# A change to a kernel

A Trainium2 kernel in Tile for eight cores. Each change is traced through the code before it is run; then its result is given, and at the end why.

## The inputs

From the reference program:

~~~python
kernel_name = 'mk_flamingo_gated_d1_seqx_r8_0825c8'
~~~

The reference program's inputs, by name, type and shape, before any split over the cores:

~~~text
x: bfloat16 [16, 64, 256]
ctx_1024: bfloat16 [16, 64, 128]
g_xattn: bfloat16 [1]
g_ffn: bfloat16 [1]
L0_xattn_Wq: bfloat16 [256, 2048]
L0_xattn_Wk: bfloat16 [128, 2048]
L0_xattn_Wv: bfloat16 [128, 2048]
L0_xattn_Wo: bfloat16 [2048, 256]
L0_xattn_gq: bfloat16 [128]
L0_xattn_gk: bfloat16 [128]
L0_ffn_ln1_w: bfloat16 [256]
L0_ffn_ln2_w: bfloat16 [256]
L0_ffn_wq: bfloat16 [256, 2048]
L0_ffn_wk: bfloat16 [256, 2048]
L0_ffn_wv: bfloat16 [256, 2048]
L0_ffn_wo: bfloat16 [2048, 256]
L0_ffn_gate_w: bfloat16 [16, 256]
L0_ffn_eg_w: bfloat16 [16, 176, 256]
L0_ffn_eu_w: bfloat16 [16, 176, 256]
L0_ffn_ed_w: bfloat16 [16, 256, 176]
L0_ffn_sg_w: bfloat16 [352, 256]
L0_ffn_su_w: bfloat16 [352, 256]
L0_ffn_sd_w: bfloat16 [256, 352]
~~~

## The kernel

This version passes the check below.

~~~python
import ml_dtypes
import numpy as np
import concourse.bass as bass
from concourse import mybir
from concourse.libnrt import PhysicalAddress, get_dma_mask_from_physical, logical_to_physical_core_id
BF = mybir.dt.bfloat16
F32 = mybir.dt.float32
ACT = mybir.ActivationFunctionType
ALU = mybir.AluOpType
AX = mybir.AxisListType
ET = mybir.EngineType
R8 = ("core_a", "core_b", "hbm")
def input_shard_spec():
    return {
        "x": (R8, None, None),
        "ctx_1024": (R8, None, None),
        "L0_ffn_eg_w": (R8, None, None),
        "L0_ffn_eu_w": (R8, None, None),
        "L0_ffn_ed_w": (R8, None, None),
    }
def kernel(tc, ins, outs):
    nc = tc.nc
    with (
        tc.sbuf_pool(name="w", bufs=1) as W,
        tc.sbuf_pool(name="a", bufs=1) as A,
        tc.sbuf_pool(name="d", bufs=5) as D,
        tc.sbuf_pool(name="m", bufs=5) as M,
        tc.psum_pool(name="pp", bufs=5) as PP,
        tc.psum_pool(name="ps", bufs=2) as PS,
        tc.psum_pool(name="po", bufs=1) as PO,
        tc.manual_schedule(engines={ET.PE, ET.SP, ET.Activation, ET.DVE, ET.Pool}),
    ):
        body(tc, nc, ins, outs, W, A, D, M, PP, PS, PO)
def body(tc, nc, ins, outs, W, A, D, M, PP, PS, PO):
    out = outs[0]
    groups = [list(range(8))]
    GR = [(0, 4), (4, 8), (8, 12), (12, 16)]
    gqn = A.tile([2, 128], BF, name="gqn")
    nc.gpsimd.dma_start(out=gqn[0:1, :], in_=ins["L0_xattn_gq"].rearrange("(o p) -> o p", o=1))
    nc.gpsimd.dma_start(out=gqn[1:2, :], in_=ins["L0_xattn_gk"].rearrange("(o p) -> o p", o=1))
    ident = A.tile([128, 128], BF, name="ident")
    nc.gpsimd.memset(ident[:], 0.0)
    nc.gpsimd.affine_select(out=ident[:], in_=ident[:], pattern=[[-1, 128]], compare_op=ALU.not_equal,
                            fill=1.0, base=0, channel_multiplier=1)
    gg = A.tile([128, 2], BF, name="gg")
    nc.gpsimd.dma_start(out=gg[:, 0:1], in_=ins["g_xattn"].rearrange("(o p) -> o p", o=1).broadcast_to([128, 1]))
    nc.gpsimd.dma_start(out=gg[:, 1:2], in_=ins["g_ffn"].rearrange("(o p) -> o p", o=1).broadcast_to([128, 1]))
    ones = A.tile([128, 64], BF, name="ones")
    nc.vector.memset(ones[:], 1.0)
    eps = A.tile([128, 4], F32, name="eps")
    for i, v in enumerate((1e-5, 1e-11, 128e-5, 1e-6)):
        nc.vector.memset(eps[:, i:i + 1], v)
    nc.scalar.preload_act_table_set("natural_log_exp_and_others")
    ctx = A.tile([128, 128], BF, name="ctx")
    nc.sync.dma_start(out=ctx[:], in_=ins["ctx_1024"].rearrange("b s c -> (b s) c"))
    xt = A.tile([128, 256], BF, name="xt")
    nc.sync.dma_start(out=xt[:], in_=ins["x"].rearrange("b s c -> (b s) c"))
    def ld_n(name, parts, kk):
        w = 2048 // parts
        v = ins[name].rearrange("(k p) n -> p k n", p=128)
        ts = [W.tile([128, kk, w], BF, name=f"{name}_{i}") for i in range(parts)]
        return ts, lambda i: nc.sync.dma_start(out=ts[i][:], in_=v[:, :, i * w:(i + 1) * w])
    def load_n(name, parts, kk):
        ts, ld = ld_n(name, parts, kk)
        for i in range(parts):
            ld(i)
        return ts
    def load_o(name):
        ts = [W.tile([128, 8, 256], BF, name=f"{name}_{i}") for i in range(2)]
        v = ins[name].rearrange("(h p) n -> p h n", p=128)
        return ts, [lambda i=i: nc.sync.dma_start(out=ts[i][:], in_=v[:, i * 8:(i + 1) * 8, :]) for i in range(2)]
    Wk, ld_Wk = ld_n("L0_xattn_Wk", 4, 1)
    Wq, ld_Wq = ld_n("L0_xattn_Wq", 4, 2)
    ld_Wk(0)
    ld_Wk(1)
    ld_Wq(0)
    ld_Wk(2)
    ld_Wq(1)
    ld_Wk(3)
    ld_Wq(2)
    ld_Wq(3)
    Wv = load_n("L0_xattn_Wv", 2, 1)
    Wo, ld_Wo = load_o("L0_xattn_Wo")
    wo, ld_wo = load_o("L0_ffn_wo")
    parn = A.tile([4, 128], BF, name="parn")
    gate = A.tile([16, 256], BF, name="gate")
    mf = np.where(np.tril(np.ones((64, 64))) > 0, 0.0, -1e9).astype(ml_dtypes.bfloat16)
    mtab = nc.inline_tensor(np.concatenate([mf, mf], 0))
    mask = A.tile([128, 64], BF, name="mask")
    egn = W.tile([128, 2, 3, 256], BF, name="egn")
    edn = W.tile([128, 2, 384], BF, name="edn")
    pid = nc.sync.partition_id()
    eg = ("L0_ffn_eg_w", "L0_ffn_eu_w")
    sg = ("L0_ffn_sg_w", "L0_ffn_su_w")
    edv = ins["L0_ffn_ed_w"].rearrange("e (k p) i -> p e k i", p=128)
    wq, wk = ([W.tile([128, 2, 1024], BF, name=f"{nm}{i}") for i in range(2)] for nm in ("wq", "wk"))
    def ld_qk(t, nm, i):
        return nc.sync.dma_start(out=t[i][:], in_=ins[nm].rearrange("(k p) n -> p k n", p=128)[:, :, i * 1024:(i + 1) * 1024])
    def ld_eg(m):
        nc.sync.dma_start(out=egn[:, m, 0:2, :], in_=ins[eg[m]][:, 0:128, :].rearrange("e p d -> p e d"))
    def ld_eg2(m):
        for x in range(2):
            nc.sync.dma_start(out=egn[x * 64:x * 64 + 48, m, 2, :], in_=ins[eg[m]][x, 128:176, :])
            nc.sync.dma_start(out=egn[x * 64 + 48:x * 64 + 64, m, 2, :], in_=ins[sg[m]][bass.ds(pid * 32 + x * 16, 16), :])
    def ld_ed(x):
        nc.sync.dma_start(out=edn[:, :, x * 128:(x + 1) * 128], in_=edv[:, x, :, 0:128])
        nc.sync.dma_start(out=edn[:, :, 256 + x * 64:256 + x * 64 + 48], in_=edv[:, x, :, 128:176])
        nc.sync.dma_start(out=edn[:, :, 256 + x * 64 + 48:256 + x * 64 + 64],
                          in_=ins["L0_ffn_sd_w"][:, bass.ds(pid * 32 + x * 16, 16)].rearrange("(k p) i -> p k i", p=128))
    ld_Wo[0]()
    ld_eg(0)
    ld_eg(1)
    ld_Wo[1]()
    ld_eg2(0)
    ld_qk(wq, "L0_ffn_wq", 0)
    ld_eg2(1)
    ld_qk(wk, "L0_ffn_wk", 0)
    ld_ed(0)
    nc.sync.dma_start(out=parn[0:2, :], in_=ins["L0_ffn_ln1_w"].rearrange("(k p) -> k p", p=128))
    nc.sync.dma_start(out=parn[2:4, :], in_=ins["L0_ffn_ln2_w"].rearrange("(k p) -> k p", p=128))
    ld_qk(wq, "L0_ffn_wq", 1)
    ld_ed(1)
    nc.sync.dma_start(out=mask[:], in_=mtab[:, :])
    last_qk = ld_qk(wk, "L0_ffn_wk", 1)
    nc.sync.dma_start(out=gate[:], in_=ins["L0_ffn_gate_w"][:, :])
    wv = load_n("L0_ffn_wv", 2, 2)
    sgn = W.tile([96, 2, 256], BF, name="sgn")
    nc.sync.dma_start(out=sgn[:, 0, :], in_=ins["L0_ffn_sg_w"][256:352, :])
    nc.sync.dma_start(out=sgn[:, 1, :], in_=ins["L0_ffn_su_w"][256:352, :])
    sdn = W.tile([128, 2, 96], BF, name="sdn")
    nc.sync.dma_start(out=sdn[:], in_=ins["L0_ffn_sd_w"][:, 256:352].rearrange("(k p) i -> p k i", p=128))
    ld_wo[0]()
    ld_wo[1]()
    tg = A.tile([128, 2], F32, name="tg")
    t_e = A.tile([128, 2], F32, name="t_e")
    t_s = A.tile([128, 2], F32, name="t_s")
    def tanh_abs():
        nc.gpsimd.tensor_scalar(out=t_s[:], in0=gg[:], scalar1=0.0, scalar2=2.0, op0=ALU.is_ge, op1=ALU.mult)
        nc.gpsimd.tensor_scalar(out=t_s[:], in0=t_s[:], scalar1=-1.0, scalar2=None, op0=ALU.add)
        nc.gpsimd.tensor_mul(t_e[:], gg[:], t_s[:])
    def tanh_exp():
        nc.scalar.activation(t_e[:], t_e[:], ACT.Exp, scale=-2.0)
    def tanh_dve(i):
        if i == 0:
            nc.vector.tensor_scalar(out=tg[:], in0=t_e[:], scalar1=1.0, scalar2=None, op0=ALU.add)
        else:
            nc.vector.reciprocal(tg[:], tg[:])
    def tanh_pool():
        nc.gpsimd.tensor_scalar(out=t_e[:], in0=t_e[:], scalar1=-1.0, scalar2=1.0, op0=ALU.mult, op1=ALU.add)
        nc.gpsimd.tensor_mul(t_e[:], t_e[:], t_s[:])
        nc.gpsimd.tensor_mul(tg[:], tg[:], t_e[:])
    def tp_tile(n, w):
        t = PS.tile([128, n * w], BF, name="tp", tag="s")
        return t[:].rearrange("p (n w) -> p n w", n=n)
    def warm(n, rows=128):
        w = PP.tile([128, 512], F32, name="warm", tag="mm")
        for _ in range(n):
            nc.tensor.matmul(w[0:64, :], lhsT=ones[:], rhs=ones[:, 0:1].broadcast_to([128, 512]),
                             start=True, stop=True)
    def copy(eng, out, in_):
        if eng == "a":
            nc.scalar.copy(out, in_)
        else:
            nc.vector.tensor_copy(out, in_)
    def stats(src, key):
        st = A.tile([128, 6], F32, name=f"st{key}")
        mv = A.tile([128, 2], F32, name=f"mv{key}")
        nc.vector.bn_stats(st[:], src)
        nc.vector.bn_aggr(mv[:], st[:])
        return mv
    def rsqrt(src, scale, bias, key, n=1):
        r = A.tile([128, n], F32, name=f"rs{key}")
        nc.scalar.activation(r[:], src, ACT.Ln, scale=scale, bias=bias)
        nc.scalar.activation(r[:], r[:], ACT.Exp, scale=-0.5)
        return r
    def transpose2(src, key):
        dst = A.tile([128, 2, 128], BF, name=f"T{key}")
        ps = tp_tile(2, 128)
        for k in range(2):
            nc.tensor.transpose(ps[:, k, :], src[:, k * 128:(k + 1) * 128], ident[:])
        nc.scalar.copy(dst[:], ps)
        return dst
    mhalf = A.tile([128, 1], F32, name="mhalf")
    nc.gpsimd.memset(mhalf[:], -0.5)
    def rsqrt_g(src, scale, bias, key):
        r = A.tile([128, 1], F32, name=f"rg{key}")
        nc.gpsimd.tensor_scalar(out=r[:], in0=src, scalar1=scale, scalar2=bias, op0=ALU.mult, op1=ALU.add)
        nc.gpsimd.tensor_tensor(out=r[:], in0=r[:], in1=mhalf[:], op=ALU.pow)
        return r
    def transpose_diag(src, scale, key, wcol, engs):
        dst = A.tile([128, 2, 128], BF, name=f"T{key}")
        dg = A.tile([128, 128], BF, name=f"dg{key}")
        nc.vector.tensor_scalar(out=dg[:], in0=ident[:], scalar1=scale, scalar2=None, op0=ALU.mult)
        def go():
            for k in range(2):
                ps = PS.tile([128, 128], F32, name="tpd", tag="s")
                nc.tensor.matmul(ps[:], lhsT=src[:, k * 128:(k + 1) * 128], rhs=dg[:], start=True, stop=True)
                w = par[:, wcol + k:wcol + k + 1]
                if engs[k] == "d":
                    nc.vector.tensor_scalar(out=dst[:, k, :], in0=ps[:], scalar1=w, scalar2=None, op0=ALU.mult)
                else:
                    nc.scalar.activation(dst[:, k, :], ps[:], ACT.Copy, scale=w)
            return dst
        return go
    mv0 = stats(xt[:], "0")
    h0 = A.tile([128, 256], BF, name="h0")
    gqf = A.tile([128, 2], F32, name="gqf")
    gqk = A.tile([128, 1], F32, name="gqk")
    ctxT = A.tile([128, 1, 128], BF, name="ctxT")
    warm(4)
    ctp = tp_tile(1, 128)
    nc.tensor.transpose(ctp[:, 0, :], ctx[:], ident[:])
    nc.scalar.copy(ctxT[:], ctp)
    rs0 = rsqrt(mv0[:, 1:2], 1.0, eps[:, 0:1], "0")
    warm(2)
    every = [A.tile([128, 3 + i, 256], BF, name=f"every{i}") for i in range(2)]
    for i in range(2):
        nc.gpsimd.memset(every[i][:], 0.0)
    cs = [A.tile([128, 4, 128], BF, name=f"cs{i}") for i in range(6)]
    for i in (4, 5):
        nc.gpsimd.memset(cs[i][:], 1.0)
    wall = [W.tile([128, 8, 768], BF, name=f"wall{c}") for c in range(3)]
    weights = tc.collective(replica_groups=groups, shared_outs=[w[:] for w in wall], sems=3)
    cc = weights.__enter__()
    tanh_abs()
    nc.vector.tensor_scalar(out=h0[:], in0=xt[:], scalar1=mv0[:, 0:1], scalar2=rs0[:, 0:1],
                            op0=ALU.subtract, op1=ALU.mult)
    kT = A.tile([128, 16, 128], BF, name="kT")
    ksq = A.tile([128, 16, 128], BF, name="ksq")
    def proj_K(g):
        ps = PP.tile([128, 4, 128], F32, name="ps", tag="mm")
        for j in range(4):
            h = g * 4 + j
            nc.tensor.matmul(ps[:, j, :], lhsT=Wk[h // 4][:, 0, (h % 4) * 128:(h % 4 + 1) * 128], rhs=ctxT[:, 0, :],
                             start=True, stop=True)
        def kt():
            nc.vector.tensor_scalar(out=kT[:, g * 4:g * 4 + 4, :], in0=ps[:], scalar1=gqk[:, 0:1], scalar2=None,
                                    op0=ALU.mult)
        return kt, lambda: nc.scalar.activation(ksq[:, g * 4:g * 4 + 4, :], ps[:], ACT.Square)
    def proj_T(w, hT, dst, g, eng):
        ps = PP.tile([128, 4, 128], F32, name="ps", tag="mm")
        for j in range(4):
            h = g * 4 + j
            per = 16 // len(w)
            for k in range(2):
                nc.tensor.matmul(ps[:, j, :], lhsT=w[h // per][:, k, (h % per) * 128:(h % per + 1) * 128],
                                 rhs=hT[:, k, :], start=(k == 0), stop=(k == 1))
        return lambda: copy(eng, dst[:, g * 4:g * 4 + 4, :], ps[:])
    def proj_V(wsrc, aT, kk, dst, g, b, eng):
        ps = PP.tile([128, 4, 128], F32, name="ps", tag="mm")
        for k in range(kk):
            for p in range(2):
                w = wsrc[g][:, k, :].rearrange("p (h t d) -> p t h d", t=2, d=128)[:, p, :, :]
                nc.tensor.matmul(ps[p * 64:(p + 1) * 64, :, :], lhsT=aT[:, k, b * 64:(b + 1) * 64], rhs=w,
                                 start=(k == 0), stop=(k == kk - 1), skip_group_check=True)
        d = dst[:, b, g * 4:(g + 1) * 4, :]
        return lambda: copy(eng, d, ps[:])
    def scores(qT, kTt, gr, masked):
        h0_, h1_ = gr
        n = h1_ - h0_
        s = PS.tile([128, n, 64], F32, name="s", tag="s")
        if masked:
            for b in range(2):
                nc.tensor.matmul(s[b * 64:(b + 1) * 64, :, :], lhsT=ident[:, b * 64:(b + 1) * 64],
                                 rhs=mask[:].unsqueeze(1).broadcast_to([128, n, 64]), start=True, stop=False,
                                 skip_group_check=True)
        for j in range(n):
            h = h0_ + j
            for b in range(2):
                nc.tensor.matmul(s[b * 64:(b + 1) * 64, j, :], lhsT=qT[:, h, b * 64:(b + 1) * 64],
                                 rhs=kTt[:, h, b * 64:(b + 1) * 64], start=not masked, stop=True,
                                 skip_group_check=True)
        return s
    def p_transpose(P):
        pt = tp_tile(2, 128)
        for j in range(2):
            nc.tensor.transpose(pt[:, j, :], P[:, 2 * j:2 * j + 2, :], ident[:])
        pts = D.tile([128, 2, 128], BF, name="pts", tag="pts")
        return pts, lambda eng="a": copy(eng, pts[:], pt)
    def pv(g, pts, V, oT, tgs=None):
        gr = GR[g]
        n = (gr[1] - gr[0]) // 2
        opp = [PP.tile([128, n, 128], F32, name=f"ops{p}", tag="mm") for p in range(2)]
        for hp in range(n):
            for b in range(2):
                for p in range(2):
                    nc.tensor.matmul(opp[p][:, hp, b * 64:(b + 1) * 64],
                                     lhsT=V[p * 64:(p + 1) * 64, b, gr[0] // 2 + hp, :],
                                     rhs=pts[p * 64:(p + 1) * 64, hp, b * 64:(b + 1) * 64],
                                     start=True, stop=True)
        oTv = oT[:, gr[0]:gr[1], :].rearrange("p (h t) q -> p t h q", t=2)
        def ev():
            if tgs is None:
                nc.vector.tensor_copy(oTv[:, 0, :, :], opp[0][:])
                nc.scalar.copy(oTv[:, 1, :, :], opp[1][:])
            else:
                nc.vector.tensor_scalar(out=oTv[:, 0, :, :], in0=opp[0][:], scalar1=tgs, scalar2=None, op0=ALU.mult)
                nc.scalar.activation(oTv[:, 1, :, :], opp[1][:], ACT.Copy, scale=tgs)
        return ev
    def oproj(oT, wo_t, o_ps, gr, stop=False):
        for h in range(*gr):
            nc.tensor.matmul(o_ps[:], lhsT=oT[:, h, :], rhs=wo_t[h // 8][:, h % 8, :], start=False,
                             stop=stop and h == gr[1] - 1, skip_group_check=True)
    def bc(t, n):
        return t[:].unsqueeze(2).broadcast_to([128, n, 64])
    def exp_(S, scale):
        P = D.tile([128, 4, 64], BF, name="P", tag="P")
        nc.scalar.activation(P[:], S[:], ACT.Exp, scale=scale)
        return P
    def sums(P, sm):
        nc.vector.tensor_reduce(out=sm, in_=P[:], axis=AX.X, op=ALU.add)
    def recip(sm):
        nc.vector.reciprocal(sm, sm)
    def norm(eng, P, sm):
        Pn = D.tile([128, 4, 64], BF, name="Pn", tag="Pn")
        eng.tensor_mul(Pn[:], P[:], sm.unsqueeze(2).broadcast_to([128, 4, 64]))
        return Pn
    qT = A.tile([128, 16, 128], BF, name="qT")
    qsq = A.tile([128, 16, 128], BF, name="qsq")
    Rk = A.tile([128, 16, 64], F32, name="Rk")
    rq = A.tile([128, 16], F32, name="rq")
    def rk_make(g):
        ps = PS.tile([128, 8, 64], F32, name="rkp", tag="s")
        for b in range(2):
            nc.tensor.matmul(ps[b * 64:(b + 1) * 64, :, :], lhsT=ones[:, 0:64],
                             rhs=ksq[:, g * 8:(g + 1) * 8, b * 64:(b + 1) * 64], start=True, stop=True,
                             skip_group_check=True)
        def act():
            nc.scalar.activation(Rk[:, g * 8:(g + 1) * 8, :], ps[:], ACT.Ln, scale=1.0 / 128, bias=eps[:, 0:1])
            nc.scalar.activation(Rk[:, g * 8:(g + 1) * 8, :], Rk[:, g * 8:(g + 1) * 8, :], ACT.Exp, scale=-0.5)
        return act
    def qsq_make(eng, g):
        d = qT[:, g * 4:g * 4 + 4, :]
        eng.tensor_mul(qsq[:, g * 4:g * 4 + 4, :], d, d)
    def rq_make(gr):
        sqp = PO.tile([128, gr[1] - gr[0]], F32, name="sqp", tag="o")
        for h in range(*gr):
            nc.tensor.matmul(sqp[:, h - gr[0]:h - gr[0] + 1], lhsT=qsq[:, h, :], rhs=ones[:, 0:1], start=True, stop=True)
        r = rq[:, gr[0]:gr[1]]
        nc.scalar.activation(r, sqp[:], ACT.Ln, scale=1.0, bias=eps[:, 2:3])
        nc.scalar.activation(r, r, ACT.Exp, scale=-0.5)
    def s_mul(g, s):
        S = D.tile([128, 4, 64], F32, name="S", tag="S")
        nc.vector.tensor_mul(S[:], s[:], Rk[:, GR[g][0]:GR[g][1], :])
        return S
    def s_max(S):
        mx = D.tile([128, 4], F32, name="mx", tag="mx")
        nc.vector.reduce_max(mx[:], S[:], axis=AX.X)
        return mx
    def s_sub(S, mx, eng=nc.vector):
        eng.tensor_sub(S[:], S[:], bc(mx, 4))
    def soft0_b(g, S, eng):
        eng.tensor_mul(S[:], S[:], rq[:, GR[g][0]:GR[g][1]].unsqueeze(2).broadcast_to([128, 4, 64]))
    own = [W.tile([128, 768], BF, name=f"own{c}") for c in range(3)]
    gT = W.tile([128, 2, 16], BF, name="gT")
    def own_t(c, eng="a"):
        ps = PP.tile([128, 6, 128], BF, name="tpe", tag="mm")
        for m in range(2):
            for k in range(2):
                nc.tensor.transpose(ps[:, m * 2 + k, :], egn[:, m, c, k * 128:(k + 1) * 128], ident[:])
        for k in range(2):
            nc.tensor.transpose(ps[:, 4 + k, :], edn[:, k, c * 128:(c + 1) * 128], ident[:])
        return lambda: copy(eng, own[c][:].rearrange("p (a j) -> p a j", a=6), ps[:])
    V0 = A.tile([128, 2, 8, 128], BF, name="V0")
    par = A.tile([128, 4], F32, name="par")
    oT = A.tile([128, 16, 128], BF, name="oT0")
    V = nc.vector
    G = nc.gpsimd
    k0, sq0 = proj_K(0)
    gqp = tp_tile(1, 2)
    nc.tensor.transpose(gqp[:, 0, :], gqn[:], ident[0:2, 0:2])
    V.tensor_copy(gqf[:], gqp[:, 0, :])
    V.tensor_mul(gqk[:], gqf[:, 0:1], gqf[:, 1:2])
    sq0()
    k0()
    h0T = transpose2(h0, "0")
    k1, sq1 = proj_K(1)
    sq1()
    k1()
    q0 = proj_T(Wq, h0T, qT, 0, "a")
    q0()
    r0 = rk_make(0)
    r0()
    q1 = proj_T(Wq, h0T, qT, 1, "d")
    q1()
    qsq_make(G, 0)
    qsq_make(G, 1)
    k2, sq2 = proj_K(2)
    k2()
    k3, sq3 = proj_K(3)
    sq3()
    sq2()
    tanh_exp()
    s0 = scores(qT, kT, GR[0], False)
    S0 = s_mul(0, s0)
    q2 = proj_T(Wq, h0T, qT, 2, "a")
    q2()
    s1 = scores(qT, kT, GR[1], False)
    S1 = s_mul(1, s1)
    tanh_dve(0)
    warm(1)
    r1 = rk_make(1)
    r1()
    k3()
    tanh_dve(1)
    x0 = s_max(S0)
    x1_ = s_max(S1)
    s_sub(S0, x0)
    qsq_make(G, 2)
    tanh_pool()
    q3 = proj_T(Wq, h0T, qT, 3, "a")
    rq_make((0, 8))
    q3()
    s2 = scores(qT, kT, GR[2], False)
    S2 = s_mul(2, s2)
    soft0_b(0, S0, G)
    s_sub(S1, x1_, G)
    soft0_b(1, S1, G)
    x2_ = s_max(S2)
    qsq_make(V, 3)
    v00 = proj_V(Wv, ctxT, 1, V0, 0, 0, "a")
    v01 = proj_V(Wv, ctxT, 1, V0, 0, 1, "a")
    v00()
    warm(3)
    s3 = scores(qT, kT, GR[3], False)
    S3 = s_mul(3, s3)
    s_sub(S2, x2_)
    x3 = s_max(S3)
    sm = A.tile([128, 16], F32, name="sm0")
    P0 = exp_(S0, 1.0)
    warm(1)
    rq_make((8, 16))
    s_sub(S3, x3)
    soft0_b(2, S2, G)
    soft0_b(3, S3, G)
    v10 = proj_V(Wv, ctxT, 1, V0, 1, 0, "a")
    v11 = proj_V(Wv, ctxT, 1, V0, 1, 1, "a")
    P1 = exp_(S1, 1.0)
    v01()
    sums(P0, sm[:, 0:4])
    recip(sm[:, 0:4])
    Pn0 = norm(G, P0, sm[:, 0:4])
    P2 = exp_(S2, 1.0)
    P3 = exp_(S3, 1.0)
    sums(P1, sm[:, 4:8])
    recip(sm[:, 4:8])
    Pn1 = norm(G, P1, sm[:, 4:8])
    sums(P2, sm[:, 8:12])
    sums(P3, sm[:, 12:16])
    recip(sm[:, 8:16])
    Pn2 = norm(G, P2, sm[:, 8:12])
    Pn3 = norm(V, P3, sm[:, 12:16])
    o0 = PO.tile([128, 256], F32, name="o0", tag="o")
    nc.tensor.matmul(o0[:], lhsT=ident[:], rhs=xt[:], start=True, stop=False, skip_group_check=True)
    warm(4)
    pts0, e0 = p_transpose(Pn0)
    v10()
    e0()
    warm(2)
    pts1, e1 = p_transpose(Pn1)
    v11()
    e1()
    tg0 = tg[:, 0:1]
    pv(0, pts0, V0, oT, tg0)()
    pts3, e3 = p_transpose(Pn3)
    e3()
    pv(1, pts1, V0, oT, tg0)()
    pts2, e2 = p_transpose(Pn2)
    e2("d")
    oproj(oT, Wo, o0, GR[0])
    pv(3, pts3, V0, oT, tg0)()
    pv(2, pts2, V0, oT, tg0)()
    oproj(oT, Wo, o0, GR[1])
    oproj(oT, Wo, o0, GR[3])
    oproj(oT, Wo, o0, GR[2], True)
    parp = tp_tile(1, 4)
    nc.tensor.transpose(parp[:, 0, :], parn[:], ident[0:4, 0:4])
    ow0 = own_t(0)
    ow1 = own_t(1, "d")
    mv1 = stats(o0[:], "1")
    c1 = rsqrt(mv1[:, 1:2], 1.0 + 1e-6, eps[:, 1:2], "c1")
    rs1 = rsqrt_g(mv1[:, 1:2], 1.0, 1e-5, "1")
    h1 = A.tile([128, 256], BF, name="h1")
    nc.vector.tensor_scalar(out=h1[:], in0=o0[:], scalar1=mv1[:, 0:1], scalar2=None, op0=ALU.subtract)
    nc.vector.tensor_copy(par[:], parp[:, 0, :])
    x1 = A.tile([128, 256], F32, name="x1")
    nc.scalar.copy(x1[:], o0[:])
    ow2 = own_t(2, "d")
    h1T = transpose_diag(h1, c1[:, 0:1], "1", 0, "da")()
    ow0()
    ow1()
    ow2()
    warm(1)
    hid = A.tile([128, 256], F32, name="hid")
    hh_ = A.tile([128, 2, 256], BF, name="hidp")
    nc.gpsimd.tensor_scalar(out=hid[:], in0=x1[:], scalar1=mv1[:, 0:1], scalar2=rs1[:, 0:1],
                            op0=ALU.subtract, op1=ALU.mult)
    nc.gpsimd.tensor_copy(hh_[:, 0, :], hid[:])
    nc.gpsimd.tensor_sub(hh_[:, 1, :], hid[:], hh_[:, 0, :])
    incs = []
    for c in range(3):
        incs.append(cc.remote_dma_broadcast_einops(wall[c][:], own[c][:], remote_sem=cc.sems[c],
                                                   repeat="R p f -> S p R f"))
        if c == 0:
            tc.add_manual_dep(cc.last_trigger.ins, last_qk.ins.name,
                              mybir.DependencyInfo(mybir.DependencyClass.Sync, mybir.DependencyReason.DATA),
                              reason="weights of the attention go first")
    for c in range(3):
        cc.wait_inc(cc.sems[c], incs[c], acquire=[wall[c][:]])
    weights.__exit__(None, None, None)
    q2 = A.tile([128, 16, 128], BF, name="q2")
    k2 = A.tile([128, 16, 128], BF, name="k2")
    sc = float(1.0 / np.sqrt(128.0))
    def s_mask(s):
        S = D.tile([128, 4, 64], F32, name="S", tag="S")
        nc.vector.tensor_tensor(out=S[:], in0=s[:], in1=mask[:].unsqueeze(1).broadcast_to([128, 4, 64]), op=ALU.add)
        return S
    V2 = A.tile([128, 2, 8, 128], BF, name="V2")
    sm = A.tile([128, 16], F32, name="sm1")
    oT = A.tile([128, 16, 128], BF, name="oT1")
    o1 = PO.tile([128, 256], F32, name="o1", tag="o")
    proj_T(wq, h1T, q2, 0, "a")()
    proj_T(wk, h1T, k2, 0, "d")()
    proj_T(wq, h1T, q2, 1, "a")()
    proj_T(wk, h1T, k2, 1, "a")()
    s0 = scores(q2, k2, GR[0], False)
    S0 = s_mask(s0)
    proj_T(wq, h1T, q2, 2, "a")()
    s1 = scores(q2, k2, GR[1], False)
    x0 = s_max(S0)
    s_sub(S0, x0)
    S1 = s_mask(s1)
    P0 = exp_(S0, sc)
    x1m = s_max(S1)
    s_sub(S1, x1m, G)
    proj_T(wk, h1T, k2, 2, "a")()
    proj_T(wq, h1T, q2, 3, "a")()
    proj_T(wk, h1T, k2, 3, "a")()
    s2 = scores(q2, k2, GR[2], False)
    sums(P0, sm[:, 0:4])
    S2 = s_mask(s2)
    recip(sm[:, 0:4])
    x2m = s_max(S2)
    Pn0 = norm(G, P0, sm[:, 0:4])
    v00 = proj_V(wv, h1T, 2, V2, 0, 0, "a")
    P1 = exp_(S1, sc)
    v00()
    s_sub(S2, x2m, G)
    s3 = scores(q2, k2, GR[3], False)
    S3 = s_mask(s3)
    sums(P1, sm[:, 4:8])
    x3m = s_max(S3)
    recip(sm[:, 4:8])
    s_sub(S3, x3m)
    Pn1 = norm(G, P1, sm[:, 4:8])
    v01 = proj_V(wv, h1T, 2, V2, 0, 1, "a")
    v01()
    pts0, e0 = p_transpose(Pn0)
    P2 = exp_(S2, sc)
    e0()
    P3 = exp_(S3, sc)
    v10 = proj_V(wv, h1T, 2, V2, 1, 0, "a")
    v11 = proj_V(wv, h1T, 2, V2, 1, 1, "a")
    pts1, e1 = p_transpose(Pn1)
    e1()
    for k in range(2):
        nc.tensor.matmul(o1[:], lhsT=ident[:], rhs=hh_[:, k, :], start=(k == 0), stop=False, skip_group_check=True)
    sums(P2, sm[:, 8:12])
    sums(P3, sm[:, 12:16])
    recip(sm[:, 8:16])
    Pn2 = norm(G, P2, sm[:, 8:12])
    Pn3 = norm(nc.vector, P3, sm[:, 12:16])
    v10()
    v11()
    pv(0, pts0, V2, oT)()
    ev1 = pv(1, pts1, V2, oT)
    pts3, e3 = p_transpose(Pn3)
    e3("d")
    ev1()
    pts2, e2 = p_transpose(Pn2)
    e2()
    oproj(oT, wo, o1, GR[0])
    pv(3, pts3, V2, oT)()
    pv(2, pts2, V2, oT)()
    oproj(oT, wo, o1, GR[1])
    oproj(oT, wo, o1, GR[3])
    oproj(oT, wo, o1, GR[2], True)
    sgT = W.tile([128, 2, 2, 96], BF, name="sgT")
    sdT = W.tile([96, 2, 128], BF, name="sdT")
    def shared_t():
        ps = PP.tile([128, 6, 128], BF, name="tps", tag="mm")
        for m in range(2):
            for k in range(2):
                nc.tensor.transpose(ps[:, m * 2 + k, 0:96], sgn[:, m, k * 128:(k + 1) * 128], ident[0:96, 0:96])
        for k in range(2):
            nc.tensor.transpose(ps[0:96, 4 + k, :], sdn[:, k, :], ident[:])
        copy("d", sgT[:].rearrange("p m k j -> p (m k) j"), ps[:, 0:4, 0:96])
        go = transpose_diag(t, r2[:, 0:1], "t", 2, "dd")
        gps = PS.tile([128, 2, 16], BF, name="tpg", tag="s")
        for k in range(2):
            nc.tensor.transpose(gps[:, k, :], gate[:, k * 128:(k + 1) * 128], ident[0:16, 0:16])
        copy("d", gT[:], gps[:])
        return go, lambda: copy("d", sdT[:], ps[0:96, 4:6, :])
    junk = A.tile([128, 256], F32, name="junk")
    ss2 = A.tile([128, 1], F32, name="ss2")
    nc.scalar.activation(junk[:], o1[:], ACT.Square, accum_out=ss2[:])
    r2 = rsqrt(ss2[:], 1.0 / 256, eps[:, 3:4], "r2")
    t = A.tile([128, 256], BF, name="t")
    nc.vector.tensor_copy(t[:], o1[:])
    nc.scalar.preload_act_table_set("silu_and_others")
    tdt, sdt = shared_t()
    warm(2)
    tT = tdt()
    sdt()
    cw = A.tile([128, 16], BF, name="cw")
    base = A.tile([128, 256], F32, name="base")
    def router():
        top = A.tile([128, 8], F32, name="top")
        nc.vector.max(top[:], lg[:])
        lx = A.tile([128, 16], F32, name="lx")
        nc.vector.tensor_scalar(out=lx[:], in0=lg[:], scalar1=top[:, 0:1], scalar2=None, op0=ALU.subtract)
        th = A.tile([128, 16], F32, name="th")
        nc.scalar.activation(th[:], lx[:], ACT.Tanh, scale=0.5)
        mk = A.tile([128, 16], F32, name="mk")
        nc.vector.tensor_scalar(out=mk[:], in0=lg[:], scalar1=top[:, 5:6], scalar2=None, op0=ALU.is_ge)
        hh_early(0)
        nc.vector.scalar_tensor_tensor(out=base[:], in0=o1[:], scalar=tg[:, 1:2], in1=x1[:], op0=ALU.mult, op1=ALU.add)
        den = A.tile([128, 16], F32, name="den")
        nc.vector.tensor_scalar(out=den[:], in0=th[:], scalar1=-1.0, scalar2=1.0, op0=ALU.mult, op1=ALU.add)
        nc.vector.reciprocal(den[:], den[:])
        ex = A.tile([128, 16], F32, name="ex")
        nc.vector.scalar_tensor_tensor(out=ex[:], in0=th[:], scalar=1.0, in1=mk[:], op0=ALU.add, op1=ALU.mult)
        nc.vector.tensor_mul(ex[:], ex[:], den[:])
        es = A.tile([128, 1], F32, name="es")
        nc.vector.tensor_reduce(out=es[:], in_=ex[:], axis=AX.X, op=ALU.add)
        nc.vector.reciprocal(es[:], es[:])
        nc.vector.tensor_scalar(out=cw[:], in0=ex[:], scalar1=es[:, 0:1], scalar2=None, op0=ALU.mult)
    mo = [PO.tile([128, 128], F32, name="mo0", tag="o"), None]
    parts = [[None]] + [[(c, r) for r in range(q * 4, q * 4 + 4)] for c in range(3) for q in range(2)]
    parts = parts[:6] + [parts[6][:2], parts[6][2:]]
    np_ = len(parts)
    state = {}
    def cs_of(i):
        if i < 6:
            return cs[i - 1][:]
        return cs[5][:, (i - 6) * 2:(i - 6) * 2 + 2, :]
    def gu_mm(i, ks):
        part = parts[i]
        rows = 96 if part[0] is None else 128
        n = len(part)
        if i not in state:
            state[i] = [None, None, PP.tile([128, n, 128], F32, name="up", tag="mm"), rows,
                        PP.tile([128, n, 128], F32, name="gp", tag="mm")]
        up, gp = state[i][2], state[i][4]
        for m, dst in ((0, gp), (1, up)):
            for j, rc in enumerate(part):
                for k in ks:
                    l = sgT[:, m, k, :] if rc is None else \
                        wall[rc[0]][:, rc[1], m * 256 + k * 128:m * 256 + (k + 1) * 128]
                    nc.tensor.matmul(dst[0:rows, j, :], lhsT=l, rhs=tT[:, k, :], start=(k == 0), stop=(k == 1),
                                     skip_group_check=True)
    def gu_act(i):
        n = len(parts[i])
        rows, gp = state[i][3:5]
        si = M.tile([128, n, 128], BF, name="si", tag="si")
        nc.scalar.activation(si[0:rows], gp[0:rows], ACT.Silu)
        state[i][0] = M.tile([128, n, 128], BF, name="hh", tag="hh")
        state[i][1] = si
    def gu(i):
        gu_mm(i, (0, 1))
        gu_act(i)
    def hh_early(i):
        hh, si, up, rows = state[i][0:4]
        nc.vector.tensor_mul(hh[0:rows], up[0:rows], si[0:rows])
    def hh_cs(i):
        hh = state[i][0]
        nc.vector.tensor_mul(hh[:], hh[:], cs_of(i))
    def hh_late(i):
        hh, si, up, rows = state[i][0:4]
        nc.vector.tensor_mul(hh[:], up[:], cs_of(i))
        nc.vector.tensor_mul(hh[:], hh[:], si[:])
    def cwm(i):
        cp = PS.tile([128, 4, 128], F32, name="cp", tag="s")
        for j, (c, r) in enumerate(parts[i]):
            nc.tensor.matmul(cp[:, j, :], lhsT=cw[:, 2 * r + c:2 * r + c + 1].broadcast_to([128, 128]), rhs=ident[:],
                             start=True, stop=True)
        nc.scalar.copy(cs[i - 1][:], cp[:])
    def down(i, hs=(0, 1)):
        for h in hs:
            if mo[h] is None:
                mo[h] = PP.tile([128, 128], F32, name="mo1", tag="mm")
            for j, rc in enumerate(parts[i]):
                if rc is None:
                    l, r_ = state[i][0][0:96, 0, :], sdT[:, h, :]
                else:
                    l = state[i][0][:, j, :]
                    r_ = wall[rc[0]][:, rc[1], 512 + h * 128:512 + (h + 1) * 128]
                nc.tensor.matmul(mo[h][:], lhsT=l, rhs=r_, start=(i == 0),
                                 stop=(i == np_ - 1 and j == len(parts[i]) - 1), skip_group_check=True)
    lg = PS.tile([128, 16], F32, name="lg", tag="s")
    nc.tensor.matmul(lg[:], lhsT=tT[:, 0, :], rhs=gT[:, 0, :], start=True, stop=False)
    gu_mm(0, (0,))
    nc.tensor.matmul(lg[:], lhsT=tT[:, 1, :], rhs=gT[:, 1, :], start=False, stop=True)
    gu_mm(0, (1,))
    gu_act(0)
    router()
    gu(1)
    hh_early(1)
    gu(2)
    hh_early(2)
    gu(3)
    cwm(1)
    down(0)
    cwm(2)
    hh_early(3)
    hh_cs(1)
    hh_cs(2)
    gu(4)
    cwm(3)
    down(1)
    cwm(4)
    hh_early(4)
    hh_cs(3)
    for q in range(2):
        nc.gpsimd.tensor_copy(cs[4 + q][0:48], cs[q][0:48])
        nc.gpsimd.tensor_copy(cs[4 + q][64:112], cs[2 + q][64:112])
    gu(5)
    down(2)
    hh_cs(4)
    gu(6)
    hh_late(5)
    down(3)
    gu(7)
    hh_late(6)
    down(4)
    hh_late(7)
    down(5)
    down(6, (0,))
    down(7, (0,))
    down(6, (1,))
    down(7, (1,))
    fin = A.tile([128, 256], BF, name="fin")
    for h in range(2):
        c = slice(h * 128, (h + 1) * 128)
        nc.vector.scalar_tensor_tensor(out=fin[:, c], in0=mo[h][:], scalar=tg[:, 1:2], in1=base[:, c],
                                       op0=ALU.mult, op1=ALU.add)
    ov = out.rearrange("(r b) s c -> (b s) r c", r=8)
    nc.sync.dma_start(out=ov[:, 0, :], in_=fin[:])
    part_of = [None, (0, 0), (0, 1), (0, 2), (1, 0), (1, 1), (1, 2), (1, 3)]
    with tc.collective(replica_groups=groups, shared_outs=[e[:] for e in every], sems=2, stream="fin") as cc:
        for arm in tc.SwitchCoreId([ET.Pool]):
            me = arm.logical % 8
            ph = [logical_to_physical_core_id(arm.logical - me + r, arm.node_id_4, trn_type="TRN2") for r in range(8)]
            masks = [get_dma_mask_from_physical(p, ph[0]) for p in ph]
            root = PhysicalAddress.from_phys(ph[0])
            if me:
                i, j = part_of[me]
                cc.remote_dma(every[i][:, j, :], fin[:], remote_sem=cc.sems[i], pid=root.pnc,
                              routing_id=root.rid, dma_engine_mask=masks[me])
            else:
                cc.wait_entry_barrier(synchronizes=[e[:] for e in every])
                cc.wait_inc(cc.sems[0], sum(m.bit_count() for m in masks[1:4]), acquire=[every[0][:]])
                cc.wait_inc(cc.sems[1], sum(m.bit_count() for m in masks[4:]), acquire=[every[1][:]])
    nc.sync.dma_start(out=ov[:, 1:4, :], in_=every[0][:])
    nc.sync.dma_start(out=ov[:, 4:8, :], in_=every[1][:])
~~~

## The check

Each version is built for the chip and then run in the instruction-level simulator with its race detector on. The run must end, and the outputs must be finite and agree with the reference within bounds. A version can fail by a data race, a semaphore race, a deadlock, NaN or inf, wrong values, a read of memory that it has not written, or a refusal by the build. The simulator fills memory that was never written with NaN and refuses most reads of bytes that still belong to an earlier tile. Tile gives a tile its slot at its first write; tiles of one tag take their slots in the order in which the code first writes them, while other ready work may be reordered; a deadlock over slots is found when the kernel is built.

## Change 1, to the kernel above

~~~diff
--- before.py
+++ after.py
@@ -297,6 +297,31 @@
                 nc.vector.tensor_scalar(out=oTv[:, 0, :, :], in0=opp[0][:], scalar1=tgs, scalar2=None, op0=ALU.mult)
                 nc.scalar.activation(oTv[:, 1, :, :], opp[1][:], ACT.Copy, scale=tgs)
         return ev
+    def proj_V2(g, eng):
+        ps = PP.tile([128, 4, 128], F32, name="ps", tag="mm")
+        for k in range(2):
+            nc.tensor.matmul(ps[:], lhsT=h1T[:, k, :], rhs=wv[g // 2][:, k, (g % 2) * 512:(g % 2 + 1) * 512],
+                             start=(k == 0), stop=(k == 1))
+        return lambda: copy(eng, V2[:, g * 4:(g + 1) * 4, :], ps[:])
+    def p_transpose2(P):
+        pt = tp_tile(4, 64)
+        for j in range(4):
+            for b in range(2):
+                r = slice(b * 64, (b + 1) * 64)
+                nc.tensor.transpose(pt[r, j, :], P[r, j, :], ident[r, r])
+        pts = D.tile([128, 4, 64], BF, name="pts2", tag="pts")
+        return pts, lambda eng="a": copy(eng, pts[:], pt)
+    def pv2(g, pts, oT):
+        opp = [PP.tile([128, 2, 128], F32, name=f"ops{p}", tag="mm") for p in range(2)]
+        for j in range(4):
+            for b in range(2):
+                r = slice(b * 64, (b + 1) * 64)
+                nc.tensor.matmul(opp[j // 2][:, j % 2, r], lhsT=V2[r, g * 4 + j, :], rhs=pts[r, j, :],
+                                 start=True, stop=True)
+        def ev():
+            nc.vector.tensor_copy(oT[:, g * 4:g * 4 + 2, :], opp[0][:])
+            nc.scalar.copy(oT[:, g * 4 + 2:g * 4 + 4, :], opp[1][:])
+        return ev
     def oproj(oT, wo_t, o_ps, gr, stop=False):
         for h in range(*gr):
             nc.tensor.matmul(o_ps[:], lhsT=oT[:, h, :], rhs=wo_t[h // 8][:, h % 8, :], start=False,
@@ -515,7 +540,7 @@
         S = D.tile([128, 4, 64], F32, name="S", tag="S")
         nc.vector.tensor_tensor(out=S[:], in0=s[:], in1=mask[:].unsqueeze(1).broadcast_to([128, 4, 64]), op=ALU.add)
         return S
-    V2 = A.tile([128, 2, 8, 128], BF, name="V2")
+    V2 = A.tile([128, 16, 128], BF, name="V2")
     sm = A.tile([128, 16], F32, name="sm1")
     oT = A.tile([128, 16, 128], BF, name="oT1")
     o1 = PO.tile([128, 256], F32, name="o1", tag="o")
@@ -542,7 +567,7 @@
     recip(sm[:, 0:4])
     x2m = s_max(S2)
     Pn0 = norm(G, P0, sm[:, 0:4])
-    v00 = proj_V(wv, h1T, 2, V2, 0, 0, "a")
+    v00 = proj_V2(0, "a")
     P1 = exp_(S1, sc)
     v00()
     s_sub(S2, x2m, G)
@@ -553,15 +578,15 @@
     recip(sm[:, 4:8])
     s_sub(S3, x3m)
     Pn1 = norm(G, P1, sm[:, 4:8])
-    v01 = proj_V(wv, h1T, 2, V2, 0, 1, "a")
+    v01 = proj_V2(1, "a")
     v01()
-    pts0, e0 = p_transpose(Pn0)
+    pts0, e0 = p_transpose2(Pn0)
     P2 = exp_(S2, sc)
     e0()
     P3 = exp_(S3, sc)
-    v10 = proj_V(wv, h1T, 2, V2, 1, 0, "a")
-    v11 = proj_V(wv, h1T, 2, V2, 1, 1, "a")
-    pts1, e1 = p_transpose(Pn1)
+    v10 = proj_V2(2, "a")
+    v11 = proj_V2(3, "a")
+    pts1, e1 = p_transpose2(Pn1)
     e1()
     for k in range(2):
         nc.tensor.matmul(o1[:], lhsT=ident[:], rhs=hh_[:, k, :], start=(k == 0), stop=False, skip_group_check=True)
@@ -572,16 +597,16 @@
     Pn3 = norm(nc.vector, P3, sm[:, 12:16])
     v10()
     v11()
-    pv(0, pts0, V2, oT)()
-    ev1 = pv(1, pts1, V2, oT)
-    pts3, e3 = p_transpose(Pn3)
+    pv2(0, pts0, oT)()
+    ev1 = pv2(1, pts1, oT)
+    pts3, e3 = p_transpose2(Pn3)
     e3("d")
     ev1()
-    pts2, e2 = p_transpose(Pn2)
+    pts2, e2 = p_transpose2(Pn2)
     e2()
     oproj(oT, wo, o1, GR[0])
-    pv(3, pts3, V2, oT)()
-    pv(2, pts2, V2, oT)()
+    pv2(3, pts3, oT)()
+    pv2(2, pts2, oT)()
     oproj(oT, wo, o1, GR[1])
     oproj(oT, wo, o1, GR[3])
     oproj(oT, wo, o1, GR[2], True)
~~~

### Trace

1. The hunks in order.
 - Hunk 1a adds `proj_V2(g, eng)`: one "mm" PSUM tile [128, 4, 128] F32, full-array matmuls, and a copy into `V2[:, g*4:(g+1)*4, :]`.
 - Hunk 1b adds `p_transpose2(P)`: one "s" PSUM tile [128, 4, 64] BF, eight 64×64 transposes, and a "pts" tile [128, 4, 64] BF.
 - Hunk 1c adds `pv2(g, pts, oT)`: two "mm" tiles [128, 2, 128] F32, eight matmuls with 64 contraction rows, and two evacuations.
 - Hunk 2 reshapes `V2` from [128, 2, 8, 128] to [128, 16, 128].
 - Hunks 3 to 5 replace the second attention's V, transpose and PV calls. The first attention keeps `proj_V`, `p_transpose` and `pv`. No semaphore is touched.

2. Names and space. `V2`, `wv` and `h1T` are locals of `body` read through closures. `wv` is assigned at the loads, `h1T` by `transpose_diag(...)()`, and `V2` just before the second attention; the first call `v00 = proj_V2(0, "a")` comes after all three. V2 is 2·8·128 = 2048 elements per partition before and 16·128 = 2048 after. The pts tile is 256 elements either way. No byte is added; closed.

3. `proj_V2` values. For g=0, `rhs=wv[0][:, k, 0:512]`, heads 0..3. For g=1, `wv[0][:, k, 512:1024]`, heads 4..7. For g=3, `wv[1][:, k, 512:1024]`, heads 12..15. `lhsT=h1T[:, k, :]` is [128 channels, 128 tokens], so the output is [128 tokens, 512] F32 = 2048 bytes, exactly one bank. `start=(k == 0)` and `stop=(k == 1)` make one group over the whole bank. The output is viewed as 4×128 and the moving operand as a flat 512: the counts agree at 512, and the order h, d is the same. Both k steps use all 128 rows, so no row tiling occurs. Values are right, with a small doubt left about whether the differing ranks are accepted.

4. Who writes V2 before it is read? `v00()` writes heads 0..3, `v01()` 4..7, `v10()` 8..11 and `v11()` 12..15. All four are called before `pv2(0, pts0, oT)()`, and Tile tracks the RAW edges. Each head is written once, on all 128 partitions (batch b at partitions b·64). Closed.

5. `p_transpose2` values. For j=0, b=0: `P[0:64, 0, :]` is [64 queries, 64 keys], `ident[0:64, 0:64]` is an identity, and the output is `pt[0:64, 0, :]`, [keys, queries]. For b=1 the slice is 64:128 throughout, and `ident[64:128, 64:128]` is again the identity. The last trip is j=3, b=1, `pt[64:128, 3, :]`. The output is BF like the input, 64 elements wide at a 128-byte start, so the two-byte pairing of transposes lands in aligned words. All 256 columns on 128 partitions get written before the copy reads them. Closed on values.

6. Where do those transposes run in the array? The b=0 input starts at partition 0 and its output at 0, so the tile is (0, 0). For b=1 both start at 64, so the tile is (64, 64). These are different row tiles writing one bank, `pt`, but on quadrants 0–1 and 2–3. The Trainium skill's PSUM page quotes AWS that different row tiles may not access the same bank at once, while its measured collision for TensorE pairs is for one bank × quadrant. The quadrants are disjoint here, so this remains possible rather than decided.

7. `pv2` values. For j=0, b=0: `lhsT=V2[0:64, g*4, :]` is [64 keys, 128 d] and `rhs=pts[0:64, 0, :]` is [64 keys, 64 queries], giving `opp[0][:, 0, 0:64]`. For b=1, rows 64:128 give `opp[0][:, 0, 64:128]`. For j=2 the target is `opp[1][:, 0, ...]`; the last, j=3, b=1, is `opp[1][:, 1, 64:128]`. The evacuation writes heads g·4, g·4+1 and then g·4+2, g·4+3, matching `oproj`. Each matmul has `start=True, stop=True`; clearing bits leaves finished data alone. Arithmetic is right.

8. Do the `pv2` matmuls overlap on one bank? Contraction rows 0..63 form row tile 0 and rows 64..127 row tile 64. The output starts at partition 0 and spans M=128, so both write all four quadrants. The b=0 and b=1 outputs of one j go to the same tile `opp[j // 2]`: 2·128·4 = 1024 bytes, one bank. The columns 0..63 and 64..127 are disjoint, but the bank and quadrants are the same.

9. Is there anything between the b=0 and b=1 matmuls? They are consecutive in the inner loop, on the same engine, with no dependency: rows, weights and columns all differ. The tensor-engine page says matmuls in different row groups run concurrently, starting about 4 ns apart. The PSUM page says two TensorE writes from different row tiles of one tiling mode into one bank × quadrant raise the collision error, wrong data included. Could Tile order them? Two TensorE instructions get queue order only, which is not enough across row tiles. So the pair is unordered in fact.

10. Does the replaced code do this? In `pv`, `lhsT=V[p * 64:(p + 1) * 64, ...]` writes `opp[p]`: each row tile has a bank of its own. The loop alternates p, so concurrent row tiles always hit different banks. The new code picks the bank by j // 2 instead of by row half, which loses that separation. This holds on each of the four `pv2` calls: eight matmuls, four b pairs per call. The suspicion follows through to a failure.

11. Remaining places. PSUM tile counts per call are unchanged: one "mm" per V projection, one "s" per transpose, two "mm" per PV. The first-write order keeps the old call order, and `ev1` still evacuates after `e3("d")`. Against five "mm" slots, `v10` and `v11` are evacuated before `pv2(0)`, so no slot cycle appears. GpSimd receives no new instruction. PSUM reads stay on Vector and Scalar.

12. Weighing. Values, slots and initialisation hold. The fault met on every schedule is the `pv2` pair from row tiles 0 and 64 writing one bank on the same quadrants; the transposes in step 6 may be flagged earlier, with the same kind of fault. A refusal over operand rank in `proj_V2` is less likely. The forecast is a data race in the form of a PSUM bank conflict.

Verdict before the run: it fails with a data race (chance of passing: 12 in 100).

### Result

The version failed with a data race.

~~~text
concourse.bass_interp.WorkerRaceCondition: Worker process crashed during simulation: 1 (exit code 1), 3 (exit code 1), 6 (exit code 1)
Worker 1 raised bass_rust.PsumBankConflict: PSUM bank conflict (core 0): PE WRITE(ops0_864) and the earlier PE WRITE(ops0_864) both use PSUM bank 2, partitions 0-31, and nothing orders them: the earlier instruction is PE instruction #662 and engine PE is only synchronized with PE instructions through #632. PSUM collision: two Tensor Engine matmuls from different row tiles (stationary operands at SBUF partitions 0 and 64, tiling mode 64x128) write the same PSUM bank quadrant (partitions 0-127 and 0-127) without ordering. The PE array runs different row tiles of one tiling mode concurrently; on  [cut]
Prior Instruction I-866 :  PE Matmult wait:S[Activation_88]>=53 out=[dt.float32@ops0_864_set:[[256, 128], [1, 64]]] in=[dt.bfloat16@pts2_830_set:[[256, 64], [1, 64]], dt.bfloat16@V2_661_set:[[2048, 64], [1, 128]]] start_tensor_calc=True stop_tensor_calc=True tile_size=(64, 128) tile_position=(0, 0) ldweights=False  layer=timed_kernel
Current Instruction I-867 :  PE Matmult out=[dt.float32@ops0_864_set+64:[[256, 128], [1, 64]]] in=[dt.bfloat16@pts2_830_set+16384:[[256, 64], [1, 64]], dt.bfloat16@V2_661_set+131072:[[2048, 64], [1, 128]]] start_tensor_calc=True stop_tensor_calc=True tile_size=(64, 128) tile_position=(64, 0) ldweights=False  layer=timed_kernel
Prior Instruction Traceback:
File "kernel.py", line 33, in kernel
body(tc, nc, ins, outs, W, A, D, M, PP, PS, PO)
File "kernel.py", line 600, in body
pv2(0, pts0, oT)()
File "kernel.py", line 319, in pv2
nc.tensor.matmul(opp[j // 2][:, j % 2, r], lhsT=V2[r, g * 4 + j, :], rhs=pts[r, j, :],
~~~

## Trying a fix

Steps 8 to 10 found it: I-866 and I-867, the j=0 pair of `pv2(0)` from partitions 0 and 64, both write `ops0_864` in PSUM bank 2. `opp[j // 2]` must become `opp[b]`, one bank per row tile, with batch-wise evacuation.

~~~diff
--- before.py
+++ after.py
@@ -313,13 +313,13 @@
         return pts, lambda eng="a": copy(eng, pts[:], pt)
     def pv2(g, pts, oT):
-        opp = [PP.tile([128, 2, 128], F32, name=f"ops{p}", tag="mm") for p in range(2)]
+        opp = [PP.tile([128, 4, 64], F32, name=f"ops{p}", tag="mm") for p in range(2)]
         for j in range(4):
             for b in range(2):
                 r = slice(b * 64, (b + 1) * 64)
-                nc.tensor.matmul(opp[j // 2][:, j % 2, r], lhsT=V2[r, g * 4 + j, :], rhs=pts[r, j, :],
+                nc.tensor.matmul(opp[b][:, j, :], lhsT=V2[r, g * 4 + j, :], rhs=pts[r, j, :],
                                  start=True, stop=True)
         def ev():
-            nc.vector.tensor_copy(oT[:, g * 4:g * 4 + 2, :], opp[0][:])
-            nc.scalar.copy(oT[:, g * 4 + 2:g * 4 + 4, :], opp[1][:])
+            nc.vector.tensor_copy(oT[:, g * 4:g * 4 + 4, 0:64], opp[0][:])
+            nc.scalar.copy(oT[:, g * 4:g * 4 + 4, 64:128], opp[1][:])
         return ev
     def oproj(oT, wo_t, o_ps, gr, stop=False):
~~~

Row tile 0 now writes only `opp[0]` and row tile 64 only `opp[1]`, two live tiles in separate banks. Each holds 4·64·4 = 1024 bytes, as before, and the two copies fill both token halves of all four heads. The "mm" count and first-write order stay. The transposes share `pt` across row tiles, but on disjoint quadrants, and they precede the reported pair in the code; a fault hidden later remains the smaller risk. Chance of passing: 90 in 100.

The patched version passed the check.

The simulator reports no fault in the patched version, which was not run on a chip. The patch cures the fault and keeps the whole change. In change 1 `oproj` on a head needed one of the two copies; on any head it now needs both. The forecast's "they precede the reported pair in the code" holds for `Pn0` and `Pn1` only: `p_transpose2(Pn3)` and `p_transpose2(Pn2)` follow `pv2(0, pts0, oT)()`.

## Why change 1 failed

The rule is in the Trainium skill's PSUM page: different row tiles of one tiling mode may run at once and must not write one bank × quadrant unordered; disjoint columns do not help. The old `pv` was protected by `opp[p]` with `V[p * 64:(p + 1) * 64, ...]`. A chip would be harmed too: the page measures error 1004 for such pairs at four or more fp32 columns per matmul, and each here writes 64.

The trace in hindsight. The forecast of the trace was right, and steps 8 to 10 decided it.

Step 12's possibility that "the transposes in step 6 may be flagged earlier" did not come about: `p_transpose2(Pn0)` is issued before `pv2(0, pts0, oT)()`, yet the report printed is for the `pv2` pair. The b=0 transposes write partitions 0 to 63 and the b=1 transposes 64 to 127, so they share no quadrant. The patched version keeps them and passes, which settles step 6's doubt for the check.

The patched version also keeps `proj_V2`, so the doubt in steps 3 and 12 about operand ranks is closed for the check.

To carry over. When matmuls of one tiling mode run on different row tiles of the array and nothing orders them, check that no two of them write one PSUM bank on the same quadrant. A PSUM tile for each row tile ensures this, as `opp[b]` does, and so do outputs on different quadrants, as in `p_transpose2`. Disjoint columns of one bank do not.
